# A change to a kernel

A Trainium2 kernel in Tile for eight cores. Each change is traced through the code before it is run; then its result is given, and at the end why.

## The inputs

From the reference program:

~~~python
kernel_name = 'mk_cond_resid_d1_seqx_r2_7c2c72'
_drawn_inputs = setup_float32
def setup_float32(seed: int=0):
    np.random.seed(seed)
    _w = jnp.asarray
    def _rec_inputs():
        import jax
        import jax.numpy as jnp
        _rk = jax.random.key(0)
        x = 7.22e-05 + 1 * jax.random.normal(jax.random.fold_in(_rk, 1), (32, 512, 512), jnp.float32)
        _lenS = 512 - jax.random.randint(jax.random.fold_in(_rk, 7), (32,), 0, max(1, 512 // 4) + 1, jnp.int32)
        _lenS2 = 512 - jax.random.randint(jax.random.fold_in(_rk, 8), (32,), 0, max(1, 512 // 4) + 1, jnp.int32)
        cond_512 = 0.0061147 + 1.02565 * jax.random.normal(jax.random.fold_in(_rk, 11), (32, 256), jnp.float32)
        return (x, cond_512)
    x, cond_512 = _rec_inputs()
    def _L0_cond_setup():
        import jax, jax.numpy as jnp
        import numpy as np
        import math
        HEAD_NUM = 16
        EPS = 1e-08
        def modulated_linear(x, s, aff_w, aff_b, w, b):
            style = s @ aff_w.T + aff_b
            w_mod = w[None, :, :] * style[:, None, :]
            demod = jax.lax.rsqrt(jnp.sum(w_mod * w_mod, axis=2) + EPS)
            w_mod = w_mod * demod[:, :, None]
            return jnp.einsum('bni,boi->bno', x, w_mod) + b
        key = jax.random.key(0)
        ks = jax.random.split(key, 6)
        B, N, F, S = (8, 512, 512, 256)
        return {'x': jax.random.normal(ks[0], (B, N, F), dtype=jnp.float32), 's': jax.random.normal(ks[1], (B, S), dtype=jnp.float32), 'k_aff_w': jax.random.normal(ks[2], (F, S), dtype=jnp.float32) * 0.02, 'k_aff_b': jnp.ones((F,), dtype=jnp.float32), 'k_w': jax.random.normal(ks[3], (F, F), dtype=jnp.float32) * 0.02, 'k_b': jnp.zeros((F,), dtype=jnp.float32), 'o_aff_w': jax.random.normal(ks[4], (F, S), dtype=jnp.float32) * 0.02, 'o_aff_b': jnp.ones((F,), dtype=jnp.float32), 'o_w': jax.random.normal(ks[5], (F, F), dtype=jnp.float32) * 0.02, 'o_b': jnp.zeros((F,), dtype=jnp.float32)}
    _L0_cond_all = _L0_cond_setup()
    _L0_cond_in = {k: v for k, v in _L0_cond_all.items() if k in ('k_aff_w', 'k_aff_b', 'k_w', 'k_b', 'o_aff_w', 'o_aff_b', 'o_w', 'o_b')}
    del _L0_cond_all
    return {'x': x, 'cond_512': cond_512, 'L0_cond_k_aff_w': _L0_cond_in['k_aff_w'], 'L0_cond_k_aff_b': _L0_cond_in['k_aff_b'], 'L0_cond_k_w': _L0_cond_in['k_w'], 'L0_cond_k_b': _L0_cond_in['k_b'], 'L0_cond_o_aff_w': _L0_cond_in['o_aff_w'], 'L0_cond_o_aff_b': _L0_cond_in['o_aff_b'], 'L0_cond_o_w': _L0_cond_in['o_w'], 'L0_cond_o_b': _L0_cond_in['o_b']}
def setup_float32(seed=0):
    import zlib
    import numpy as np
    out = dict(_drawn_inputs(seed))
    spreads = {'L0_cond_k_aff_b': (1.0, 0.2),
     'L0_cond_k_b': (0.0, 0.1),
     'L0_cond_o_aff_b': (1.0, 0.2),
     'L0_cond_o_b': (0.0, 0.1)}
    factors = {}
    for name, (base, spread) in spreads.items():
        noise = np.random.default_rng([zlib.crc32(name.encode()), seed]).standard_normal(out[name].shape)
        drawn = base * np.exp(spread * noise) if base else spread * noise
        out[name] = jnp.asarray(drawn.astype(out[name].dtype))
    for name, factor in factors.items():
        out[name] = (out[name] * factor).astype(out[name].dtype)
    return out
def setup_inputs():
    return {k: jnp.asarray(v).astype(jnp.bfloat16) for k, v in setup_float32(0).items()}
~~~

## The kernel

This version passes the check below.

~~~python
import numpy as np
import ml_dtypes
import concourse.tile as tile
from concourse import mybir, bass
from concourse.kernels.custom_comms.operand import get_peer_info
from concourse.libnrt import ArmIdentity
BF = mybir.dt.bfloat16
F32 = mybir.dt.float32
AL = mybir.AluOpType
AF = mybir.ActivationFunctionType
AX = mybir.AxisListType
ET = mybir.EngineType
CORES = ("core_a", "core_b", "hbm")
NCH = 4
P_C = [(0, 1, 0, 256), (0, 1, 256, 512), (1, 2, 0, 512), (2, 3, 0, 512), (3, 4, 0, 512)]
P_O = [(0, 1, 0, 256), (1, 2, 0, 256), (2, 4, 0, 256), (0, 2, 256, 512), (2, 4, 256, 512)]
PIECES = [P_C, P_C, P_O, P_O]
SCALE = 1.0 / (32.0 ** 0.5)
def input_shard_spec():
    return {"x": (CORES, None, None), "cond_512": (CORES, None)}
def _rank_pa(arm, r):
    base = arm.logical - arm.logical % 8
    for k in range(128):
        a = ArmIdentity(k, n=128)
        if a.logical == base + r:
            return a.pa
def _consts():
    c = np.zeros((128, 308), np.float32)
    c[:, 0:128] = np.eye(128)
    for k in range(128):
        for m in range(128):
            if k // 32 == m // 32:
                c[k, 128 + m] = 1.0 if k % 2 == m % 2 else 2.0 ** 80
        c[k, 256 + k % 32] = 1.0
    for k in range(128):
        c[k, 304 + (k // 32) % 2] = 1.0
    for ic in range(4):
        c[ic, 288 + ic * 4:288 + ic * 4 + 4] = 1.0
    return c.astype(ml_dtypes.bfloat16)
def kernel(tc, ins, outs):
    nc = tc.nc
    out = outs[0]
    PE, ACT, DVE, POOL, SP = nc.tensor, nc.scalar, nc.vector, nc.gpsimd, nc.sync
    x = ins["x"]
    of = out[:, :, :]
    cdram = nc.inline_tensor(_consts(), name="kconsts")
    mm = PE.matmul
    with (
        tc.sbuf_pool(name="st", bufs=1) as st,
        tc.sbuf_pool(name="db", bufs=1) as db,
        tc.psum_pool(name="ps", bufs=1) as pp,
    ):
        def bank(k):
            return pp.tile([128, 512], F32, name=f"b{k}", tag=f"b{k}")
        def bank16(k):
            return pp.tile([128, 1024], BF, name=f"h{k}", tag=f"b{k}")
        cst = st.tile([128, 308], BF, name="cst")
        sm = db.tile([128, 1024], BF, name="sm", tag="ld")
        cond = sm[0:4, 0:256]
        kb16 = sm[0:16, 256:384].rearrange("p (a b) -> p a b", a=4)
        abk4 = sm[0:4, 384:512]
        identF = sm[:, 512:768].bitcast(F32)
        abo4 = st.tile([4, 128], BF, name="abo4")
        obb = st.tile([128, 512], BF, name="obb")
        X = [st.tile([128, 4, 512], BF, name=f"X{i}") for i in range(NCH)]
        mk = st.tile([128, 2], F32, name="mk")
        Wk = st.tile([128, 4, 4, 512], BF, name="Wk")
        Wo = st.tile([128, 16, 512], BF, name="Wo")
        condT = st.tile([128, 2, 4], BF, name="condT")
        stk = st.tile([128, 4, 4], F32, name="stk")
        sto = st.tile([128, 4, 4], F32, name="sto")
        stk2 = st.tile([128, 4, 4], BF, name="stk2")
        lnk = st.tile([128, 16], F32, name="lnk")
        dmk = st.tile([128, 4, 4], F32, name="dmk")
        demk = st.tile([128, 16], F32, name="demk")
        kbT = st.tile([128, 16], F32, name="kbT")
        eps = st.tile([128, 1], F32, name="eps")
        V2 = st.tile([128, 16, 4, 2, 33], BF, name="V2")
        recv, rt = {}, {}
        for i in range(NCH):
            for m, k in enumerate(PIECES[i]):
                j, w = i % 3, (k[1] - k[0]) * (k[3] - k[2])
                if (j, m) not in rt:
                    rt[j, m] = st.tile([128, 7 * w], BF, name=f"r{j}_{m}")
                recv[i, k] = rt[j, m][:].rearrange("p (r c o) -> p r c o", r=7, c=k[1] - k[0])
        ident = cst[:, 0:128]
        Lm = cst[:, 128:256]
        Im = cst[:, 256:288]
        ind = cst[0:4, 288:304]
        xT, K, E, att, attT, S, T = {}, {}, {}, {}, {}, {}, {}
        order = [(i, k) for i in range(NCH) for k in PIECES[i]]
        souts = [t[:] for t in rt.values()]
        def load():
            pk = T["pk"] = db.tile([128, 4096], BF, name="pk", tag="K2")
            kw = T["kw"] = pk[:, 0:2048].rearrange("p (a s) -> p a s", a=4)
            affk = T["affk"] = pk[:, 2048:3072].rearrange("p (a s) -> p a s", a=4)
            ow = T["ow"] = db.tile([128, 4, 512], BF, name="ow", tag="R")
            ACT.dma_start(out=cst[:], in_=cdram[:, :])
            SP.dma_start(out=cond, in_=ins["cond_512"][:, :])
            SP.dma_start(out=affk, in_=ins["L0_cond_k_aff_w"][:, :].rearrange("(a p) s -> p a s", p=128))
            ACT.dma_start(out=abk4, in_=ins["L0_cond_k_aff_b"][:].rearrange("(a p) -> a p", a=4))
            SP.dma_start(out=kw, in_=ins["L0_cond_k_w"][:, :].rearrange("(a p) s -> p a s", p=128))
            loadx(0)
            ACT.dma_start(out=kb16, in_=ins["L0_cond_k_b"][:].rearrange("(a p) -> a p", a=16).unsqueeze(1).to_broadcast([16, 4, 32]))
            loadx(1)
            affo = T["affo"] = db.tile([128, 4, 256], BF, name="affo", tag="D")
            SP.dma_start(out=affo[:], in_=ins["L0_cond_o_aff_w"][:, :].rearrange("(a p) s -> p a s", p=128))
            SP.dma_start(out=abo4[:], in_=ins["L0_cond_o_aff_b"][:].rearrange("(a p) -> a p", a=4))
            SP.dma_start(out=ow[:], in_=ins["L0_cond_o_w"][:, :].rearrange("(a p) s -> p a s", p=128))
            SP.dma_start(out=obb[:], in_=ins["L0_cond_o_b"][:].unsqueeze(0).to_broadcast([128, 512]))
            loadx(2)
            loadx(3)
        def loadx(i):
            SP.dma_start(out=X[i][:], in_=x[:, i * 128:(i + 1) * 128, :].rearrange("c n f -> n c f"))
        def do_xb(i):
            POOL.tensor_tensor(X[i][:], X[i][:], obb[:].unsqueeze(1).to_broadcast([128, 4, 512]), AL.add)
        def xT_tr(i, hf, k):
            if i % 2 == 0 and hf == 0:
                xT[i // 2] = db.tile([128, 4, 4, 2, 128], BF, name="xT", tag="xT")
            b = bank16(k)
            for j in range(8):
                ic, c = 2 * hf + j // 4, j % 4
                PE.transpose(b[:, j * 128:(j + 1) * 128], X[i][:, c, ic * 128:(ic + 1) * 128], ident)
            dst = xT[i // 2][:, 2 * hf:2 * hf + 2, :, i % 2, :]
            T["xTb", i, hf] = dst, b[:].rearrange("p (a c n) -> p a c n", a=2, c=4)
        def xT_ev(i, hf, eng):
            (ACT.copy if eng is ACT else DVE.tensor_copy)(*T["xTb", i, hf])
        def do_xT(i, ks, engs):
            for hf in range(2):
                xT_tr(i, hf, ks[hf])
            for hf in range(2):
                xT_ev(i, hf, engs[hf])
        def trans_aff(a, b):
            for sc in range(2):
                for ic in range(4):
                    PE.transpose(b[:, sc * 512 + ic * 128:sc * 512 + ic * 128 + 128], a[:, ic, sc * 128:(sc + 1) * 128], ident)
        def trans_w(w, b, hf):
            for j in range(8):
                ic, oc = 2 * hf + j // 4, j % 4
                PE.transpose(b[:, j * 128:(j + 1) * 128], w[:, oc, ic * 128:(ic + 1) * 128], ident)
        def style(sb, ab, affT):
            mm(sb[:, 0:16], ab, ind, start=True, stop=False, skip_group_check=True)
            for ic in range(4):
                for sc in range(2):
                    mm(sb[:, ic * 4:ic * 4 + 4], affT[:, sc, ic * 128:(ic + 1) * 128], condT[:, sc, :], start=False, stop=(ic == 3 and sc == 1), skip_group_check=True)
        def demod(b, w2, s2, ln, dm):
            for oc in range(4):
                for ic in range(4):
                    mm(b[:, oc * 4:oc * 4 + 4], w2[:, ic, oc * 128:(oc + 1) * 128], s2[:, ic, :], start=(ic == 0), stop=(ic == 3), skip_group_check=True)
            ACT.activation(ln[:], b[:, 0:16], AF.Ln, bias=eps[:])
            ACT.activation(dm[:].rearrange("p a c -> p (a c)"), ln[:], AF.Exp, scale=-0.5)
        def shuffle(b, src, dst):
            bv = b[:, 0:16].rearrange("p (a e) -> p a e", e=4)
            for e in range(4):
                for c in range(4):
                    mm(bv[32 * c:32 * c + 32, :, e], identF[:, 32 * e:32 * e + 32], src[:, :, c], start=True, stop=True, skip_group_check=True)
            DVE.tensor_copy(dst[:], b[:, 0:16])
        def prep_k():
            affkT = T["pk"][:, 3072:4096].rearrange("p (a c) -> p a c", a=2)
            wk2 = T["wk2"] = db.tile([128, 4, 512], BF, name="wk2", tag="attT")
            b = bank16(4)
            for sc in range(2):
                PE.transpose(b[:, sc * 4:sc * 4 + 4], cond[:, sc * 128:(sc + 1) * 128], ident[0:4, 0:4])
            DVE.tensor_copy(condT[:].rearrange("p a c -> p (a c)"), b[:, 0:8])
            b = bank16(5)
            trans_aff(T["affk"], b)
            DVE.tensor_copy(T["pk"][:, 3072:4096], b[:])
            sb = bank(6)
            style(sb, abk4, affkT)
            wkT = db.tile([128, 4, 512], BF, name="wkT", tag="E")
            w = [bank16(2), bank16(3)]
            for hf in range(2):
                trans_w(T["kw"], w[hf], hf)
            DVE.tensor_copy(stk[:].rearrange("p a c -> p (a c)"), sb[:, 0:16])
            DVE.tensor_tensor(stk2[:], stk[:], stk[:], AL.mult)
            DVE.tensor_copy(wkT[:, 0:2, :].rearrange("p a n -> p (a n)"), w[0][:])
            ACT.copy(wkT[:, 2:4, :].rearrange("p a n -> p (a n)"), w[1][:])
            def scale(eng, ic, c):
                if eng is ACT:
                    ACT.activation(Wk[:, ic, c, :], wkT[:, ic, :], AF.Copy, scale=stk[:, ic, c:c + 1])
                else:
                    eng.tensor_scalar(Wk[:, ic, c, :], wkT[:, ic, :], stk[:, ic, c:c + 1], None, op0=AL.mult)
            scale(POOL, 1, 3)
            scale(POOL, 3, 3)
            for ic in range(2):
                for c in range(4):
                    if (ic, c) != (1, 3):
                        scale(DVE, ic, c)
            do_xT(0, (0, 1), (ACT, ACT))
            for c in range(4):
                scale(DVE, 2, c)
            do_xT(1, (2, 3), (DVE, ACT))
            ACT.activation(wk2[:].rearrange("p a n -> p (a n)"), wkT[:].rearrange("p a n -> p (a n)"), AF.Square)
            for c in range(3):
                scale(DVE, 3, c)
        def prep_k2(k0, k1):
            b = bank(k0)
            demod(b, T["wk2"], stk2, lnk, dmk)
            b = bank(k1)
            mm(b[:, 0:16], sm[0:16, 256:384], ident[0:16, 0:16], start=True, stop=True)
            DVE.tensor_copy(kbT[:], b[:, 0:16])
        def prep_o0():
            tq = T["tq"] = db.tile([128, 2048], BF, name="tq", tag="att")
            b = bank16(4)
            trans_aff(T["affo"], b)
            ACT.copy(tq[:, 0:1024], b[:])
        def prep_o1(k):
            tq = T["tq"]
            affoT = tq[:, 0:1024].rearrange("p (a c) -> p a c", a=2)
            T["sto2"] = tq[:, 1024:1536].rearrange("p (a b) -> p a b", a=4)
            sb = bank(k)
            style(sb, abo4[:], affoT)
            DVE.tensor_copy(sto[:].rearrange("p a c -> p (a c)"), sb[:, 0:16])
            ACT.activation(tq[:, 1024:1536].rearrange("p (a r) -> p a r", r=32), sb[:, 0:16].unsqueeze(2).to_broadcast([128, 16, 32]), AF.Square)
            R = T["R"] = db.tile([128, 4, 4, 4, 32], BF, name="R", tag="R")
            for ic in range(4):
                POOL.tensor_tensor(
                    R[:, ic], ident.rearrange("p (e d) -> p e d", e=4).unsqueeze(2).to_broadcast([128, 4, 4, 32]),
                    sto[:, ic, :].unsqueeze(1).unsqueeze(3).to_broadcast([128, 4, 4, 32]), AL.mult)
        def prep_ow(hf, k):
            if hf == 0:
                T["wo2"] = db.tile([128, 4, 512], BF, name="wo2", tag="attT")
                T["woT"] = db.tile([128, 4, 512], BF, name="woT", tag="A2")
            b = bank16(k)
            trans_w(T["ow"], b, hf)
            ACT.activation(T["wo2"][:, 2 * hf:2 * hf + 2, :].rearrange("p a n -> p (a n)"), b[:], AF.Square)
            T["owb", hf] = b
        def prep_ow2(hf):
            DVE.tensor_copy(T["woT"][:, 2 * hf:2 * hf + 2, :].rearrange("p a n -> p (a n)"), T["owb", hf][:])
        def prep_o2(k):
            wo2, sto2 = T["wo2"], T["sto2"]
            ldt = db.tile([128, 512], F32, name="ld", tag="ld")
            ld = T["ld"] = ldt[:]
            b = bank(k)
            for ic in range(4):
                mm(b[:], sto2[:, ic, :], wo2[:, ic, :], start=(ic == 0), stop=(ic == 3))
            T["ldb"] = b
        def prep_o2b():
            ACT.activation(T["ld"], T["ldb"][:], AF.Ln, bias=eps[:])
            ACT.activation(T["ld"], T["ld"], AF.Exp, scale=-0.5)
        rot, rots = [0], [(4, 5, 6, 7)]
        def nb():
            rot[0] += 1
            return rots[0][(rot[0] - 1) % len(rots[0])]
        def prep_o3(hs, ks=None):
            ld, R, woT = T["ld"], T["R"], T["woT"]
            for h in hs:
                b = bank(ks[h % len(ks)] if ks else nb())
                mm(b[:], R[:, h // 4, h % 4].rearrange("p c d -> p (c d)"), woT[:, h // 4, :], start=True, stop=True)
                if h % 2:
                    ACT.copy(Wo[:, h, :], b[:])
                    POOL.tensor_tensor(Wo[:, h, :], Wo[:, h, :], ld, AL.mult)
                else:
                    DVE.tensor_tensor(Wo[:, h, :], b[:], ld, AL.mult)
        def do_kx(pr, w, k, k2=None):
            if w == 0:
                KK = db.tile([128, 32, 4, 16, 2], BF, name="K", tag="K", bufs=2)
                T["KK", pr] = KK
                K[2 * pr], K[2 * pr + 1] = KK[:, 0:16], KK[:, 16:32]
            T["kxb", w] = [bank(k)] * 2 if k2 is None else [bank(k), bank(k2)]
            for hh in range(2):
                h = 2 * w + hh
                b = T["kxb", w][hh]
                for ic in range(4):
                    for c in range(4):
                        mm(b[32 * c:32 * c + 32, hh * 256:hh * 256 + 256], Wk[:, ic, c, h * 32:h * 32 + 32], xT[pr][:, ic, c, :, :].rearrange("p i n -> p (i n)"), start=(ic == 0), stop=(ic == 3), skip_group_check=True)
        def kx_evac(pr, w, engs):
            for hh in range(2):
                h = 2 * w + hh
                b = T["kxb", w][hh]
                dst = T["KK", pr][:, :, :, h, :].rearrange("p (f k) q t -> p t q f k", f=4)
                src = b[:, hh * 256:hh * 256 + 256].rearrange("p (f t q k) -> p t q f k", f=4, q=4, t=2)
                if engs[hh] is DVE:
                    DVE.tensor_scalar(dst, src, demk[:, h:h + 1], kbT[:, h:h + 1], op0=AL.mult, op1=AL.add)
                else:
                    ACT.activation(dst, src, AF.Identity, bias=kbT[:, h:h + 1], scale=demk[:, h:h + 1])
        def do_K2(i, hf, xs=(0, 1), eng=DVE):
            if hf == 0 and xs[0] == 0:
                T["K2"] = db.tile([128, 64, 2, 32], BF, name="K2", tag="K2")
            for x_ in xs:
                dst, src = T["K2"][:, hf * 32:hf * 32 + 32, x_, :], K[i][:, hf * 8:hf * 8 + 8].rearrange("p a q h t -> p (a q) (h t)")
                if eng is DVE:
                    DVE.tensor_scalar(dst, src, mk[:, x_:x_ + 1], None, op0=AL.mult)
                else:
                    ACT.activation(dst, src, AF.Copy, scale=mk[:, x_:x_ + 1])
        def do_V(i, k):
            bv = [bank16(k), bank16(k + 1)]
            src = [b[:].rearrange("p (a c d) -> p a c d", a=8, c=4) for b in bv]
            def tr(hf):
                for j in range(8):
                    PE.transpose(bv[hf][:, j * 128:(j + 1) * 128], K[i][:, hf * 8 + j].rearrange("p q h t -> p (q h t)"), ident)
            def ev(hf, x_, eng):
                dst = V2[:, hf * 8:hf * 8 + 8, :, x_, 0:32]
                if eng is ACT:
                    ACT.activation(dst, src[hf], AF.Copy, scale=mk[:, x_:x_ + 1])
                else:
                    DVE.tensor_scalar(dst, src[hf], mk[:, x_:x_ + 1], None, op0=AL.mult)
            T["V"] = tr, ev
        SB, OB = (0, 0, 4, 0), (4, 0, 4, 0)
        def S_banks(i, cp):
            S[i, cp] = [bank(SB[i] + 2 * cp), bank(SB[i] + 2 * cp + 1)]
        def do_S(i, cp):
            if (i, cp) not in S:
                S_banks(i, cp)
            bs = S[i, cp]
            for p in range(16):
                for q in range(4):
                    m = p * 4 + q
                    mm(bs[p // 8][32 * q:32 * q + 32, p % 8 * 64:p % 8 * 64 + 64], K[i][64 * cp:64 * cp + 64, p, q].rearrange("p h t -> p (h t)"),
                       T["K2"][64 * cp:64 * cp + 64, m].rearrange("p x (h t) -> p x t h", t=2), start=(p % 8 == 0), stop=False, skip_group_check=True)
        def do_max(i, cp):
            bs = S[i, cp]
            mx = db.tile([128, 2, 16, 2], F32, name="mx", tag="mx", bufs=2)
            for f in range(2):
                DVE.tensor_reduce(mx[:, f], bs[f][:].rearrange("p (a t j) -> p a t j", a=16, t=2), AX.X, AL.max, negate=True)
            nm = db.tile([128, 32, 2], BF, name="nm", tag="nm", bufs=2)
            DVE.tensor_scalar(nm[:], mx[:].rearrange("p f a t -> p (f a) t"), -1e-20, None, op0=AL.min)
            D = S[i, cp, "D"] = db.tile([128, 32, 16, 2], BF, name="D", tag="D1" if cp else "D")
            DVE.tensor_tensor(D[:], nm[:].unsqueeze(2).to_broadcast([128, 32, 16, 2]),
                              Im.rearrange("p (h t) -> p h t", t=2).unsqueeze(1).to_broadcast([128, 32, 16, 2]), AL.mult)
        def do_D(i, cp, fs=range(2)):
            if i not in E:
                E[i] = db.tile([128, 2, 16, 2, 32], BF, name="E", tag="E")
            for f in fs:
                b = S[i, cp][f]
                D = S[i, cp, "D"][:, f * 16:f * 16 + 16, :, :]
                mm(b[:], Lm, D.rearrange("p a h t -> p a t h"), start=False, stop=True, skip_group_check=True)
                ACT.activation(E[i][:, cp, f * 8:f * 8 + 8].rearrange("p a x m -> p (a x m)"), b[:], AF.Exp, scale=SCALE)
        def do_AV(i, u, ks=None):
            hf, qp = u // 2, u % 2
            if u == 0:
                att[i] = db.tile([128, 4, 2, 2, 2, 32, 2], BF, name="att", tag="att")
            at = att[i][:, u]
            k0 = 2 * (u % 2) if ks is None else ks[u % 2]
            bs = [bank(k0), bank(k0 + 1)]
            for f in range(2):
                bv = bs[f][:, 0:264].rearrange("p (x e d) -> p x e d", x=2, d=33)
                for e in range(4):
                    p = hf * 8 + f * 4 + e
                    for c in range(4):
                        mm(bv[32 * c:32 * c + 32, :, e, :], E[i][64 * qp:64 * qp + 64, c // 2, p, c % 2, :], V2[64 * qp:64 * qp + 64, p, c, :, :], start=True, stop=True, skip_group_check=True)
            rz = db.tile([128, 2, 8], F32, name="rz", tag="rz", bufs=2)
            bz = [bs[f][:, 0:264].rearrange("p (k d) -> p k d", d=33) for f in range(2)]
            for f in range(2):
                DVE.reciprocal(rz[:, f], bz[f][:, :, 32])
            for f in range(2):
                DVE.tensor_tensor(at[:, :, f].rearrange("p x a d b -> p x a b d"),
                                  bz[f][:, :, 0:32].rearrange("p (x a b) d -> p x a b d", b=2, x=2),
                                  rz[:, f, :].rearrange("p (x a b) -> p x a b", b=2, x=2).unsqueeze(4).to_broadcast([128, 2, 2, 2, 32]), AL.mult)
        def do_T(i, us=range(4)):
            if i not in attT:
                attT[i] = db.tile([128, 16, 128], BF, name="attT", tag=("attT", "A2", "attT", "K2")[i])
            for u in us:
                hf, qp = u // 2, u % 2
                dst = attT[i][:].rearrange("p h m -> p (h m)").bitcast(F32).rearrange("p (h hf t qp x k) -> p hf qp x k t h", h=16, t=2, qp=2, x=2, hf=2)[:, hf, qp]
                DVE.transpose(dst, att[i][:, u].rearrange("p x f a d b -> p (x f a d b)").bitcast(F32))
        def warm(b, n):
            for _ in range(n):
                mm(b[:], ident, X[0][:, 0, :], start=True, stop=True, skip_group_check=True)
        def O_part(i, hs, bs, o0=0, o1=512):
            for h in hs:
                for c in range(4):
                    mm(bs[c][:, o0:o1], attT[i][32 * c:32 * c + 32, h, :], Wo[32 * c:32 * c + 32, h, o0:o1], start=(i == 0 and h == 0), stop=(h == 15 and (i > 0 or c == 0)), skip_group_check=True)
        def Y(i, c0, c1, o0, o1):
            if i < 2:
                return X[i][:, c0:c1, o0:o1]
            if i == 2:
                v = X[i][:].rearrange("p c o -> p (c o)").rearrange("p (f c o) -> p f c o", f=2, c=4)
            else:
                if "Y" not in T:
                    T["Y"] = db.tile([128, 2, 4, 256], BF, name="Y", tag="A2")
                v = T["Y"][:]
            return v[:, o0 // 256, c0:c1, :]
        def O_res(i, bs, cs=range(4)):
            for c in cs:
                mm(bs[c][:], ident, X[i][:, c, :], start=(i > 0), stop=(i == 0), skip_group_check=True)
        def O_evac(i, bs, o0=0, o1=512, dv=(), cs=range(4)):
            for c in cs:
                dst, src = Y(i, c, c + 1, o0, o1)[:, 0], bs[c][:, o0:o1]
                if c not in dv:
                    ACT.copy(dst, src)
                else:
                    DVE.tensor_copy(dst, src)
        def send(cc, i, ks):
            for arm in tc.SwitchCoreId([ET.Pool, ET.SP], n=128):
                me = arm.logical % 8
                for k in ks:
                    src = Y(i, *k)
                    sm = cc.sems[order.index((i, k))]
                    if me:
                        info = get_peer_info(arm.pa, _rank_pa(arm, 0))
                        cc.remote_dma(recv[i, k][:, me - 1, :, :], src, remote_sem=sm, pid=info.peer_pid,
                                      routing_id=info.peer_routing_id, dma_engine_mask=info.peer_dma_mask,
                                      local_sem=cc.sems[len(order)])
                        if (i, k) == order[-1]:
                            n = bin(info.peer_dma_mask).count("1")
                            cc.wait_inc(cc.sems[len(order)], n * len(order), acquire_for_writing=[X[j][:] for j in range(NCH - 1)] + [T["Y"][:]], block_collective=True)
                    else:
                        if (i, k) == order[0]:
                            cc.wait_entry_barrier(synchronizes=[recv[order[0]]])
                        SP.dma_start(out=of[:, i * 128:i * 128 + 128, k[2]:k[3]].rearrange("(r c) n f -> n r c f", c=4)[:, 0, k[0]:k[1], :], in_=src)
                if not me:
                    for k in ks:
                        tot = sum(bin(get_peer_info(_rank_pa(arm, r), arm.pa).peer_dma_mask).count("1") for r in range(1, 8))
                        cc.wait_inc(cc.sems[order.index((i, k))], tot, acquire=[recv[i, k]])
                        dst = of[:, i * 128:i * 128 + 128, k[2]:k[3]].rearrange("(r c) n f -> n r c f", c=4)
                        for c in range(k[0], k[1]):
                            SP.dma_start(out=dst[:, 1:8, c, :], in_=recv[i, k][:, :, c - k[0], :])
        with tc.collective(replica_groups=[list(range(8))], shared_outs=souts, sems=len(order) + 2) as cc:
            with tc.manual_schedule(engines={ET.PE, ET.Activation, ET.DVE, ET.Pool, ET.SP}):
                ACT.preload_act_table_set("natural_log_exp_and_others")
                DVE.memset(Wo[:, 15, :], 0.0)
                for _ in range(7):
                    mm(bank(7)[:], Wo[:, 15, 0:128], Wo[:, 15, :], start=True, stop=True, skip_group_check=True)
                load()
                POOL.memset(eps[:], 1e-8)
                POOL.tensor_copy(mk[:], cst[:, 304:306])
                for x_ in range(2):
                    POOL.tensor_copy(V2[:, :, :, x_, 32], mk[:, x_:x_ + 1].unsqueeze(2).to_broadcast([128, 16, 4]))
                POOL.tensor_copy(identF, ident)
                prep_k()
                do_kx(0, 0, 4)
                prep_k2(0, 1)
                do_kx(0, 1, 5)
                shuffle(bank(0), dmk, demk)
                kx_evac(0, 0, (ACT, DVE))
                kx_evac(0, 1, (ACT, DVE))
                do_xb(0)
                do_xb(1)
                for w in range(2, 8):
                    do_kx(0, w, 4 + w % 4, 1 if w == 7 else None)
                    kx_evac(0, w, (ACT, DVE))
                do_K2(0, 0)
                do_K2(0, 1, (0,), ACT)
                do_K2(0, 1, (1,))
                prep_o0()
                prep_ow(0, 5)
                warm(bank(6), 3)
                do_S(0, 0)
                do_S(0, 1)
                do_max(0, 0)
                prep_ow(1, 6)
                prep_o1(7)
                warm(bank(4), 3)
                prep_ow2(0)
                do_max(0, 1)
                do_D(0, 0)
                xT_tr(2, 0, 4)
                xT_ev(2, 0, ACT)
                do_V(0, 0)
                tr, ev = T["V"]
                tr(0)
                tr(1)
                ev(0, 0, DVE)
                ev(0, 1, DVE)
                do_D(0, 1)
                xT_tr(2, 1, 7)
                prep_o2(5)
                xT_tr(3, 0, 4)
                xT_ev(2, 1, ACT)
                ev(1, 1, DVE)
                ev(1, 0, DVE)
                prep_ow2(1)
                def kx(w, k, engs=(ACT, ACT)):
                    do_kx(1, w, k)
                    kx_evac(1, w, engs)
                for i in range(NCH):
                    nx = i + 1 < NCH
                    if i == 0:
                        do_AV(i, 0, (2, 2))
                        xT_ev(3, 0, ACT)
                        xT_tr(3, 1, 7)
                        xT_ev(3, 1, DVE)
                        prep_o2b()
                        kx(0, 6)
                        kx(1, 7)
                        do_AV(i, 1, (4, 4))
                        prep_o3(range(0, 2), (0, 1))
                        do_K2(1, 0)
                        kx(2, 6)
                        prep_o3(range(2, 4), (0, 1))
                        do_AV(i, 2, (2, 2))
                        kx(3, 7)
                        prep_o3(range(4, 6), (4, 5))
                        do_K2(1, 1)
                        kx(4, 6)
                        prep_o3(range(6, 8), (0, 1))
                        do_AV(i, 3, (2, 2))
                        do_T(i, (0, 1))
                        prep_o3(range(8, 10), (4, 5))
                        kx(5, 7)
                        do_S(1, 0)
                        prep_o3(range(10, 12), (4, 5))
                        do_T(i, (2, 3))
                        do_max(1, 0)
                        kx(6, 6)
                        prep_o3(range(12, 14), (4, 5))
                        do_S(1, 1)
                        kx(7, 7)
                        prep_o3(range(14, 16), (6, 5))
                        do_D(1, 0)
                        do_max(1, 1)
                    else:
                        a = SB[i]
                        if i == 2:
                            S_banks(i + 1, 0)
                            wb = S[i + 1, 0][0]
                            warm(wb, 2)
                        do_AV(i, 0, (a + 2, a + 2))
                        if i == 1:
                            O_res(0, bs, (1, 2))
                            O_evac(0, bs, cs=(1, 2))
                            do_AV(i, 1, (a, a))
                            O_res(0, bs, (3,))
                            O_evac(0, bs, cs=(3,))
                            S_banks(i + 1, 0)
                            wb = S[i + 1, 0][0]
                            send(cc, 0, PIECES[0])
                        elif i == 2:
                            warm(wb, 2)
                            do_AV(i, 1, (a, a))
                            warm(wb, 2)
                        else:
                            O_part(i - 1, range(4, 10), bs, 256, 512)
                            do_AV(i, 1, (a, a))
                            O_part(i - 1, range(10, 16), bs, 256, 512)
                            O_evac(i - 1, bs, 256, 512)
                            wb = bank(OB[i - 1])
                            send(cc, i - 1, PIECES[i - 1][3:])
                        do_T(i, (0, 1))
                        do_AV(i, 2, (a + 2, a + 2))
                        warm(wb, 2)
                        do_AV(i, 3, (a, a))
                        do_T(i, (2, 3))
                        bs = [bank(a + c) for c in range(4)]
                        if nx:
                            do_S(i + 1, 0)
                        else:
                            warm(wb, 3)
                        O_res(i, bs, (2, 3))
                        if nx:
                            do_S(i + 1, 1)
                        else:
                            warm(wb, 1)
                        O_res(i, bs, (0, 1))
                    if i and nx:
                        do_max(i + 1, 0)
                        do_max(i + 1, 1)
                    if i == 0:
                        bs = [bank(OB[i] + c) for c in range(4)]
                    if i == 0:
                        do_K2(2, 0, (0,), eng=ACT)
                        O_part(0, range(8), bs)
                    elif i == 1:
                        do_K2(3, 0, eng=ACT)
                        do_K2(3, 1, (0,), eng=ACT)
                        O_part(1, range(8), bs)
                        do_D(2, 0)
                        do_K2(3, 1, (1,), eng=ACT)
                        O_part(1, range(8, 16), bs)
                        O_evac(1, bs, cs=(0,))
                    else:
                        O_part(i, range(16), bs, 0, 256)
                    if i == 2:
                        O_evac(i, bs, 0, 256, cs=(0,))
                        do_D(i + 1, 0)
                        O_evac(i, bs, 0, 256, cs=(1, 2, 3))
                        send(cc, i, PIECES[i][:3])
                    if nx:
                        do_V(i + 1, SB[i + 1])
                        tr, ev = T["V"]
                        tr(0)
                        ev(0, 0, DVE)
                        ev(0, 1, DVE)
                        do_D(i + 1, 1)
                        if i == 0:
                            do_K2(2, 0, (1,), eng=ACT)
                            do_K2(2, 1, eng=ACT)
                        tr(1)
                        ev(1, 1, DVE)
                        ev(1, 0, DVE)
                    if i < 2:
                        if i == 0:
                            O_part(i, range(8, 16), bs)
                            for o in (0, 256):
                                DVE.tensor_tensor(X[0][:, 0, o:o + 256], bs[0][:, o:o + 256], X[0][:, 0, o:o + 256], AL.add)
                        else:
                            O_evac(1, bs, cs=range(1, 4))
                            send(cc, 1, PIECES[1])
                        do_xb(i + 2)
                    elif i == 2:
                        O_part(i, range(4), bs, 256, 512)
                    else:
                        credit = cc.remote_sem_update_broadcast(cc.sems[len(order) + 1], release=[rt[0, m][:] for m in range(5)]).ins
                        cc.wait_inc(cc.sems[len(order) + 1], credit.remote_sem_inc(), acquire_for_writing=[rt[0, m][:] for m in range(5)], block_collective=True)
                        O_evac(i, bs, 0, 256, (1, 3))
                        send(cc, i, PIECES[i][:3])
                        O_part(i, range(16), bs, 256, 512)
                        O_evac(i, bs, 256, 512, (1, 3))
                        send(cc, i, PIECES[i][3:])
~~~

## The check

Each version is built for the chip and then run in the instruction-level simulator with its race detector on. The run must end, and the outputs must be finite and agree with the reference within bounds. A version can fail by a data race, a semaphore race, a deadlock, NaN or inf, wrong values, a read of memory that it has not written, or a refusal by the build. The simulator fills memory that was never written with NaN and refuses most reads of bytes that still belong to an earlier tile. Tile gives a tile its slot at its first write; tiles of one tag take their slots in the order in which the code first writes them, while other ready work may be reordered; a deadlock over slots is found when the kernel is built.

## Change 1, to the kernel above

~~~diff
--- before.py
+++ after.py
@@ -69,6 +69,7 @@
         condT = st.tile([128, 2, 4], BF, name="condT")
         stk = st.tile([128, 4, 4], F32, name="stk")
         sto = st.tile([128, 4, 4], F32, name="sto")
+        sto2 = st.tile([128, 4, 128], BF, name="sto2")
         stk2 = st.tile([128, 4, 4], BF, name="stk2")
         lnk = st.tile([128, 16], F32, name="lnk")
         dmk = st.tile([128, 4, 4], F32, name="dmk")
@@ -207,11 +208,11 @@
         def prep_o1(k):
             tq = T["tq"]
             affoT = tq[:, 0:1024].rearrange("p (a c) -> p a c", a=2)
-            T["sto2"] = tq[:, 1024:1536].rearrange("p (a b) -> p a b", a=4)
+            T["sto2"] = sto2
             sb = bank(k)
             style(sb, abo4[:], affoT)
             DVE.tensor_copy(sto[:].rearrange("p a c -> p (a c)"), sb[:, 0:16])
-            ACT.activation(tq[:, 1024:1536].rearrange("p (a r) -> p a r", r=32), sb[:, 0:16].unsqueeze(2).to_broadcast([128, 16, 32]), AF.Square)
+            ACT.activation(sto2[:].rearrange("p a (c r) -> p (a c) r", r=32), sb[:, 0:16].unsqueeze(2).to_broadcast([128, 16, 32]), AF.Square)
             R = T["R"] = db.tile([128, 4, 4, 4, 32], BF, name="R", tag="R")
             for ic in range(4):
                 POOL.tensor_tensor(
@@ -410,8 +411,9 @@
             with tc.manual_schedule(engines={ET.PE, ET.Activation, ET.DVE, ET.Pool, ET.SP}):
                 ACT.preload_act_table_set("natural_log_exp_and_others")
                 DVE.memset(Wo[:, 15, :], 0.0)
-                for _ in range(7):
-                    mm(bank(7)[:], Wo[:, 15, 0:128], Wo[:, 15, :], start=True, stop=True, skip_group_check=True)
+                b7 = bank(7)
+                for _ in range(6):
+                    mm(b7[:], Wo[:, 15, 0:128], Wo[:, 15, :], start=True, stop=True, skip_group_check=True)
                 load()
                 POOL.memset(eps[:], 1e-8)
                 POOL.tensor_copy(mk[:], cst[:, 304:306])
@@ -442,7 +444,6 @@
                 prep_ow(1, 6)
                 prep_o1(7)
                 warm(bank(4), 3)
-                prep_ow2(0)
                 do_max(0, 1)
                 do_D(0, 0)
                 xT_tr(2, 0, 4)
@@ -455,12 +456,10 @@
                 ev(0, 1, DVE)
                 do_D(0, 1)
                 xT_tr(2, 1, 7)
-                prep_o2(5)
                 xT_tr(3, 0, 4)
                 xT_ev(2, 1, ACT)
                 ev(1, 1, DVE)
                 ev(1, 0, DVE)
-                prep_ow2(1)
                 def kx(w, k, engs=(ACT, ACT)):
                     do_kx(1, w, k)
                     kx_evac(1, w, engs)
@@ -471,23 +470,26 @@
                         xT_ev(3, 0, ACT)
                         xT_tr(3, 1, 7)
                         xT_ev(3, 1, DVE)
+                        prep_ow2(0)
+                        kx(0, 0)
+                        kx(1, 1)
+                        prep_o2(5)
                         prep_o2b()
-                        kx(0, 6)
-                        kx(1, 7)
-                        do_AV(i, 1, (4, 4))
+                        prep_ow2(1)
+                        do_AV(i, 1, (2, 2))
+                        kx(2, 6)
                         prep_o3(range(0, 2), (0, 1))
                         do_K2(1, 0)
-                        kx(2, 6)
-                        prep_o3(range(2, 4), (0, 1))
                         do_AV(i, 2, (2, 2))
                         kx(3, 7)
-                        prep_o3(range(4, 6), (4, 5))
+                        prep_o3(range(2, 4), (4, 5))
+                        prep_o3(range(4, 6), (0, 1))
                         do_K2(1, 1)
                         kx(4, 6)
-                        prep_o3(range(6, 8), (0, 1))
+                        prep_o3(range(6, 8), (4, 5))
                         do_AV(i, 3, (2, 2))
                         do_T(i, (0, 1))
-                        prep_o3(range(8, 10), (4, 5))
+                        prep_o3(range(8, 10), (0, 1))
                         kx(5, 7)
                         do_S(1, 0)
                         prep_o3(range(10, 12), (4, 5))
~~~

### Trace

1. The hunks, in order.
 - Hunk 1 adds `sto2 = st.tile([128, 4, 128], BF)`, a permanent SBUF tile of 1024 bytes per partition.
 - Hunk 2 makes `T["sto2"]` that tile and sends the `AF.Square` output there instead of to `tq[:, 1024:1536]` (tag `att`).
 - Hunk 3 makes the opening warm-up one tile of tag `b7` with 6 matmuls, where there were 7 tiles.
 - Hunks 4 and 5 remove `prep_ow2(0)`, `prep_o2(5)` and `prep_ow2(1)` from before the loop.
 - Hunk 6 places them inside `i == 0`, moves `kx(0)`/`kx(1)` to banks 0/1, moves `do_AV(0,1)` to banks 2/3, moves `kx(2)` earlier, and changes the `prep_o3` banks.

2. Does the new tile fit? The totals in bytes per partition, with each tile padded to 32:
 - `st`: cst 640, abo4 256, obb 1024, X 16384, mk 32, Wk and Wo 32768, condT 32, stk, sto, lnk, dmk, demk and kbT 384, stk2 32, eps 32, V2 8448. The receive tiles are 3 × 7 × 2048 × 2 = 86016. With `sto2` at 1024 the sum is 147072.
 - `db`: ld 2048, K2 8192, R 4096, D 2048, D1 2048, xT 8192, attT 4096, E 4096, att 4096, A2 4096, K 2 × 8192, mx 512, nm 256, rz 128, which is 59392 + 896 = 60288.
 - Together 207360. The Trainium skill's SBUF page gives about 208 KiB usable, so about 5,500 bytes remain.

3. Is the new operand shaped and written correctly? `sto2[:].rearrange("p a (c r) -> p (a c) r", r=32)` has a=4, c=4, r=32, which is [128, 16, 32] with contiguous steps. The input `sb[:, 0:16]` broadcast to [128, 16, 32] has the same shape. Column 4·ic+c lands at `sto2[:, ic, 32c:32c+32]`, the layout the old view had. `prep_o2` reads `sto2[:, ic, :]`, [128, 128] bf16 in SBUF, as the stationary operand. The local name in `prep_o2` comes from `T["sto2"]`; `prep_o1` never assigns the name, so the closure finds the outer tile. All 512 columns are written in `prep_o1(7)` before `prep_o2(5)`.

4. Does tag `att` survive the later `prep_o2`? `att[0]` is first written by DVE in `do_AV(0, 0)`, now before `prep_o2`. Were `sto2` still in `tq`, `tq` would wait for a reader queued behind its own replacement. With the new tile, the last access to `tq` is `affoT` in `style(sb, abo4[:], affoT)`, well before the loop. The slot frees in time.

5. The opening warm-up: six matmuls each with `start=True` write `b7` on one engine in queue order, and nobody reads the result. The next tile of that tag is `do_kx(0, 3, 7)`, after the last of them. Harmless.

6. Bank 5 by hand. `prep_ow(0, 5)` writes it, ACT squares it into `wo2`, and `T["owb", 0]` keeps it. The operations between are `warm(bank(6))`, S on 0–3, `prep_ow(1, 6)`, `prep_o1(7)`, `warm(bank(4))`, `xT_tr(2,0,4)`, V on 0/1, `xT_tr(2,1,7)`, `xT_tr(3,0,4)`, AV on 2/3 and `xT_tr(3,1,7)`. None takes 5. `prep_ow2(0)` then reads it, and only after that `prep_o2(5)` writes a new tile, which `prep_o2b` drains by Ln. The next user is `prep_o3` h=3 with `ks[1] = 5`, later still.

7. Bank 6 is held by `T["owb", 1]` from `prep_ow(1, 6)`. Would an earlier `kx(…, 6)` block on it? `kx(0)` moved to 0 and `kx(1)` to 1; the first user of 6 is `kx(2, 6)`, placed after `prep_ow2(1)`. It then cycles through `kx(4, 6)`, `kx(6, 6)` and `prep_o3` h=14, each following the previous evacuation. No circular wait.

8. Banks 0 and 1: V's tiles finish with `ev(0, …)` and `ev(1, …)` before the loop. Then come `kx(0,0)`, `kx(1,1)`, `prep_o3` h=0/1, h=4/5, h=8/9, and `do_S(1, 0)`. Each evacuation is written before the next first write, and h=8/9 precedes `do_S(1, 0)`.

9. Banks 2, 3, 4 and 7.
 - 2/3: `do_D(0,1)` ends S, then AV u=0, 1, 2, 3, each read by reciprocal and multiply before the next, then `do_S(1, 1)`.
 - 4: `xT_ev(3, 0, ACT)` precedes h=2; then h=6, 10, 12, and `bs` at the end.
 - 7: `xT_ev(3,1,DVE)` precedes `kx(3,7)`, then 5 and 7.
 - Bank 5 continues with h=7, 11, 13, 15.
 Every reuse follows the previous tile's last reader in code order.

10. SBUF tags touched by the delay.
 - `attT`: `wo2` is last read in `prep_o2(5)`; `attT[0]` is first written in `do_T(i, (0, 1))`, later.
 - `A2`: `woT` is first written in `prep_ow2(0)` and last read at h=15; `attT[1]` comes at i=1.
 - `ld`: `sm` was last read in `shuffle` and the `kbT` matmul, before `prep_o2b` writes.
 - `R`: `ow` ended in `prep_ow(1, 6)`, unmoved.

11. Does any read precede its data? `xT[1]` has four evacuations, all before `kx(0, 0)`. `ld` is finished before h=0. `woT[:, 0:2]` serves h 0–7 and `woT[:, 2:4]` h 8–15; both copies precede `prep_o3`. `do_K2(1, …)` reads `K[1]`, the second half of the pair completed before the loop, so the moved `kx` calls cannot starve it. Both halves precede `do_S(1, 0)`.

12. Is any work lost? `kx` runs w=0 through 7 once each, and `prep_o3` covers 0–1, 2–3, through 14–15 once each. The last `kx(7, 7)` precedes `do_K2(2, …)`, the first reader of `K[2]`.

13. Same-bank use by several engines: bank 5 is read by ACT, later by DVE, then written by PE in a new tile. Tile orders two engines on one bank within a tile, and the slot release orders the next. In `do_kx` the `start=True` for hh=1 clears bits of hh=0's finished sums; per the Trainium skill's PSUM page only bits are cleared, not data. Those sums take no more additions.

14. Weighing: no fault was found. The riskiest new access is `prep_o2`'s read of `sto2` after `att[0]` has taken the `att` slot; `sto2 = st.tile([128, 4, 128], BF, name="sto2")` closes it. Bank 6 is closed by `prep_ow2(1)` standing before `kx(2, 6)`. The arithmetic is unchanged, so the forecast is a pass.

Verdict before the run: it passes the check (chance of passing: 92 in 100).

### Result

The version passed the check.

## Why change 1 passed

A near version deadlocked:

~~~text
concourse.bass_interp.DeadlockException: Deadlock detected!
Tile att_882 (needed by I-920, InstTensorTensor from kernel.py::347) is waiting for a slot of tag 'att' (without tag= or offset=, a tile's tag is its name) of pool 'db' (bufs=1); all of that tag's slots are held by tq_617.
If the tiles on a line above must be live at the same time, raise bufs= for their tag or give some of them another tag.
Core 0, ins I-921, InstTensorTensor from kernel.py::347 deadlocked waiting for instruction I-920, InstTensorTensor from kernel.py::347 to start in instruction I-921
[cut]
~~~

From that version to this one:

~~~diff
--- before.py
+++ after.py
@@ -70,4 +70,5 @@
         stk = st.tile([128, 4, 4], F32, name="stk")
         sto = st.tile([128, 4, 4], F32, name="sto")
+        sto2 = st.tile([128, 4, 128], BF, name="sto2")
         stk2 = st.tile([128, 4, 4], BF, name="stk2")
         lnk = st.tile([128, 16], F32, name="lnk")
@@ -208,9 +209,9 @@
             tq = T["tq"]
             affoT = tq[:, 0:1024].rearrange("p (a c) -> p a c", a=2)
-            T["sto2"] = tq[:, 1024:1536].rearrange("p (a b) -> p a b", a=4)
+            T["sto2"] = sto2
             sb = bank(k)
             style(sb, abo4[:], affoT)
             DVE.tensor_copy(sto[:].rearrange("p a c -> p (a c)"), sb[:, 0:16])
-            ACT.activation(tq[:, 1024:1536].rearrange("p (a r) -> p a r", r=32), sb[:, 0:16].unsqueeze(2).to_broadcast([128, 16, 32]), AF.Square)
+            ACT.activation(sto2[:].rearrange("p a (c r) -> p (a c) r", r=32), sb[:, 0:16].unsqueeze(2).to_broadcast([128, 16, 32]), AF.Square)
             R = T["R"] = db.tile([128, 4, 4, 4, 32], BF, name="R", tag="R")
             for ic in range(4):
@@ -411,6 +412,7 @@
                 ACT.preload_act_table_set("natural_log_exp_and_others")
                 DVE.memset(Wo[:, 15, :], 0.0)
-                for _ in range(7):
-                    mm(bank(7)[:], Wo[:, 15, 0:128], Wo[:, 15, :], start=True, stop=True, skip_group_check=True)
+                b7 = bank(7)
+                for _ in range(6):
+                    mm(b7[:], Wo[:, 15, 0:128], Wo[:, 15, :], start=True, stop=True, skip_group_check=True)
                 load()
                 POOL.memset(eps[:], 1e-8)
~~~

The place most likely to break is tag `att`, which has one slot. `prep_o0` puts `tq` there, and `do_AV(i, 0, (2, 2))` replaces it with `att[0]`. In this change `prep_o2(5)` comes after that call. Its stationary operand must therefore no longer lie in `tq`.

`sto2 = st.tile([128, 4, 128], BF, name="sto2")` and `T["sto2"] = sto2` ensure this. The last reader of `tq` is then the `affoT` read in `style`, before the loop.

The near version kept `T["sto2"] = tq[:, 1024:1536]`. Its message says that `att_882`, needed by a tensor-tensor instruction, waits while `tq_617` holds the slot.

With DVE in code order, as the message shows for I-920 and I-921, the code gives this cycle. The DVE multiply in `do_AV` waits for `tq`. `prep_ow2(0)` stands behind it on DVE and must read bank 5. `prep_o2(5)` needs bank 5, and it is the last reader of `tq`. A second link closes the cycle too: `kx(0, 0)` stands before `prep_o2(5)` on PE and reads `xT[1]`, which `xT_ev(3, 1, DVE)`, also behind that multiply, must first fill. The other lines that differ, the warm-up on `b7`, do not touch tag `att`.

In the kernel before the change the same view was safe, because `prep_ow2(0)` and `prep_o2(5)` stood before `do_AV(i, 0, (2, 2))`. The deciding rule comes from the message and the code: a tile's first write waits until its tag has a free slot.

The trace in hindsight. The forecast was right. Step 4 decided it: it named `att[0]` as the tile that replaces `tq` and `style` as the last reader once `sto2` is separate. The recount agrees: 147072 + 60288 = 207360 bytes, about 5,500 below the usable space of about 208 KiB; no other tile takes bank 5 between `prep_ow(0, 5)` and `prep_ow2(0)`, or bank 6 between `prep_ow(1, 6)` and `prep_ow2(1)`; `kx` covers w 0 to 7 and `prep_o3` h 0 to 15 once each. Step 4 left out the links through bank 5 and `xT[1]`, either of which completes the near version's cycle. The pass settles the space and bank-rotation doubts for the build and simulator; a chip was not run.

To carry over. When a reader is moved past the first write of another tile in a one-slot tag, check whether its operand is a view of the tile that holds that slot, and whether the reader depends on work queued behind that write.
